# A change to a kernel

A Trainium2 kernel in Tile. Each change is traced through the code before it is run; then its result is given, and at the end why.

## The inputs

From the reference program:

~~~python
kernel_name = 'mk_xattn_seq_d1_seqx_r4_9cd3ae'
~~~

The reference program's inputs, by name, type and shape:

~~~text
x: float32 [8, 256, 512]
ctx_2048: float32 [8, 256, 512]
mask_BxS2_bf1: bool [8, 256]
L0_xattn_ln1_w: float32 [512]
L0_xattn_ln1_b: float32 [512]
L0_xattn_q_w: float32 [512, 512]
L0_xattn_q_b: float32 [512]
L0_xattn_k_w: float32 [512, 512]
L0_xattn_k_b: float32 [512]
L0_xattn_v_w: float32 [512, 512]
L0_xattn_v_b: float32 [512]
L0_xattn_cproj_w: float32 [512, 512]
L0_xattn_cproj_b: float32 [512]
L0_xattn_ln2_w: float32 [512]
L0_xattn_ln2_b: float32 [512]
L0_xattn_fc_w: float32 [512, 2048]
L0_xattn_fc_b: float32 [2048]
L0_xattn_proj_w: float32 [2048, 512]
L0_xattn_proj_b: float32 [512]
~~~

## The kernel

This version passes the check below.

~~~python
import math
from contextlib import ExitStack
import concourse.bass as bass
import concourse.tile as tile
from concourse import mybir
from concourse.bass import ts
from concourse.masks import make_identity
from concourse._compat import with_exitstack
F32 = mybir.dt.float32
U8 = mybir.dt.uint8
AF = mybir.ActivationFunctionType
ALU = mybir.AluOpType
PSUM = bass.MemoryType.PSUM
P = 128
EPS = 1e-5
FLT_MAX = 3.4028234663852886e38
@with_exitstack
def tile_xattn_block(
    ctx: ExitStack,
    tc: tile.TileContext,
    x: bass.AP,
    enc: bass.AP,
    mask: bass.AP,
    ln1_w: bass.AP,
    ln1_b: bass.AP,
    q_w: bass.AP,
    q_b: bass.AP,
    k_w: bass.AP,
    k_b: bass.AP,
    v_w: bass.AP,
    v_b: bass.AP,
    cproj_w: bass.AP,
    cproj_b: bass.AP,
    ln2_w: bass.AP,
    ln2_b: bass.AP,
    fc_w: bass.AP,
    fc_b: bass.AP,
    proj_w: bass.AP,
    proj_b: bass.AP,
    out: bass.AP,
):
    nc = tc.nc
    B, S, D = x.shape
    SK = enc.shape[1]
    INNER = fc_w.shape[1]
    HD = 32
    GB = 2
    NG = B // GB
    G = GB * S
    NT = G // P
    NC = D // P
    NQ = S // P
    NK = SK // P
    NHG = D // P
    HPG = P // HD
    NF = INNER // P
    SCALE = 1.0 / math.sqrt(HD)
    HI, HC, HF, HD2 = INNER // 2, NC // 2, NF // 2, D // 2
    UG = NHG * GB
    xf = x.rearrange("b s d -> (b s) d")
    ef = enc.rearrange("b s d -> (b s) d")
    of = out.rearrange("b s d -> (b s) d")
    const = ctx.enter_context(tc.tile_pool(name="const", bufs=1))
    wts = ctx.enter_context(tc.tile_pool(name="wts", bufs=1))
    small = ctx.enter_context(tc.tile_pool(name="small", bufs=4))
    both = ctx.enter_context(tc.tile_pool(name="both", bufs=1))
    hid_dram = [tc.dram_tile([G, D], F32, name=f"hid_dram_{g}") for g in range(NG)]
    qkv_dram = {
        (g, n): tc.dram_tile([G, D] if n == "v" else [D, G], F32, name=f"{n}_dram_{g}")
        for g in range(NG)
        for n in ("kT", "qT", "v")
    }
    att_dram = tc.dram_tile([P, NHG, G], F32, name="att_dram")
    ctx.enter_context(tc.manual_schedule(engines=None))
    ident = const.tile([P, P], F32, name="ident")
    make_identity(nc, ident)
    neg_half = const.tile([P, NT], F32, name="neg_half")
    nc.gpsimd.memset(neg_half, -0.5)
    vecs = [(ln1_w, NC), (ln1_b, NC), (q_b, NC), (k_b, NC), (v_b, NC), (ln2_w, NC), (ln2_b, NC), (fc_b, NF)]
    n_rows = sum(n for _, n in vecs)
    rows = const.tile([n_rows, P], F32, name="rows")
    cols = const.tile([P, n_rows], F32, name="cols")
    at, col_of = 0, []
    for vec, n in vecs:
        nc.gpsimd.dma_start(rows[at : at + n, :], vec.rearrange("(n p) -> n p", p=P))
        col_of.append(at)
        at += n
    c_ln1w, c_ln1b, c_qb, c_kb, c_vb, c_ln2w, c_ln2b, c_fcb = col_of
    def col(base, i):
        return cols[:, base + i : base + i + 1]
    projb = const.tile([P, D], F32, name="projb")
    QUARTERS = ("11", "12", "21", "22")
    QI = {n: i for i, n in enumerate(QUARTERS + ("s2", "s3", "s4"))}
    QI |= {"t1": 4, "t2": 5, "t4": 6}
    class Operand:
        def __init__(self, t):
            self.t = t
        def __getitem__(self, n):
            return self.t[:, QI[n]]
    def weight(name, w, f=0):
        a = Operand(wts.tile([P, 7, HC, S], F32, tag="w", bufs=4, name=name))
        step = HI if w.shape[1] > D else S
        src = w.rearrange("(c p) n -> p c n", p=P)
        for n, k, at in (("11", 0, 0), ("12", HC, 0), ("21", 0, 1), ("22", HC, 1)):
            at = f + at * step
            nc.sync.dma_start(a[n], src[:, k : k + HC, at : at + S])
        return a
    A_SUMS = (
        ("s3", "11", "21", ALU.subtract),
        ("21", "21", "22", ALU.add),
        ("s2", "21", "11", ALU.subtract),
        ("s4", "12", "s2", ALU.subtract),
    )
    B_SUMS = (
        ("t1", "12", "11", ALU.subtract),
        ("t2", "22", "t1", ALU.subtract),
        ("12", "22", "12", ALU.subtract),
        ("t4", "21", "t2", ALU.subtract),
    )
    def sum_up(eng, x, table, *which):
        for i in which:
            to, a, b, op = table[i]
            eng.tensor_tensor(x[to], x[a], x[b], op)
    def load_tiles(pool, src, tag, name):
        tiles = []
        for t in range(NT):
            xt = pool.tile([P, D], F32, tag=tag, bufs=NT, name=f"{name}_{t}")
            nc.sync.dma_start(xt, src[ts(t, P), :])
            tiles.append(xt)
        return tiles
    def group_of(x, g):
        return x[g * G : (g + 1) * G, :]
    def layer_norm(tiles, tag):
        mv = small.tile([P, NT, 2], F32, tag="mv", name=f"mv_{tag}")
        rstd = small.tile([P, NT], F32, tag="rstd", name=f"rstd_{tag}")
        def stats(t):
            st = small.tile([P, nc.vector.BN_STATS_DIM], F32, tag="st", name=f"st_{tag}_{t}")
            nc.vector.bn_stats(st, tiles[t])
            nc.vector.bn_aggr(mv[:, t, :], st)
        def roots():
            ve = small.tile([P, NT], F32, tag="ve", name=f"ve_{tag}")
            nc.gpsimd.tensor_scalar_add(ve, mv[:, :, 1], EPS)
            nc.gpsimd.tensor_tensor(rstd, ve, neg_half, ALU.pow)
        def normalise(t):
            nc.vector.tensor_scalar(
                tiles[t], tiles[t], mv[:, t, 0:1], rstd[:, t : t + 1], ALU.subtract, ALU.mult
            )
        return (
            [lambda t=t: stats(t) for t in range(NT)],
            roots,
            [lambda t=t: normalise(t) for t in range(NT)],
        )
    def turn(ps, tiles, c):
        for t, xt in enumerate(tiles):
            nc.tensor.transpose(ps[:, ts(t, P)], xt[:, ts(c, P)], ident)
    def tokens_operand(pool, tag, name):
        return Operand(pool.tile([P, 7, HC, S], F32, tag=tag, bufs=1, name=name))
    def chunk(x, c):
        j = c // HC
        return x.t[:, 2 * j : 2 * j + 2, c % HC, :]
    def halves(ps):
        return ps.rearrange("p (k s) -> p k s", k=2)
    def residual(pool, src, tag, name):
        t = pool.tile([P, NT, D], F32, tag=tag, bufs=1, name=name)
        nc.sync.dma_start(t, src.rearrange("(t p) d -> p t d", p=P))
        return t
    ys, hids, fcw = {}, {}, {}
    def load_hid(g):
        hids[g] = load_tiles(both, hid_dram[g], "xt", f"hm_{g}")
    def turn_hid(ps, g, c):
        if c == 0:
            ys[g] = tokens_operand(both, "cT", f"y_{g}")
        turn(ps, hids[g], c)
        nc.vector.tensor_scalar(
            chunk(ys[g], c), halves(ps), col(c_ln2w, c), col(c_ln2b, c), ALU.mult, ALU.add
        )
    with ExitStack() as att:
        work = att.enter_context(tc.tile_pool(name="attwork", bufs=2))
        cb = work.tile([P, D], F32, tag="cb", bufs=1, name="cb")
        ps_s = att.enter_context(tc.tile_pool(name="ps_s", bufs=4, space=PSUM))
        ps_t = att.enter_context(tc.tile_pool(name="ps_t", bufs=2, space=PSUM))
        ps_m = att.enter_context(tc.tile_pool(name="ps_m", bufs=1, space=PSUM))
        mbias, ctxT, xnT, vs, qk, probs, stats, res = ({} for _ in range(8))
        ctxs, xs, att_in, ws = {}, {}, {}, {}
        def load_mask(g):
            mu = work.tile([P, GB, SK], U8, tag="mu", name=f"mu_{g}")
            for i in range(GB):
                nc.gpsimd.dma_start(mu[:, i, :], mask[g * GB + i].partition_broadcast(P))
            mbias[g] = (mu, work.tile([P, GB, SK], F32, tag="mb", name=f"mb_{g}"))
        def make_mask(g):
            mu, mb = mbias[g]
            nc.vector.tensor_scalar(mb, mu, -1.0, FLT_MAX, ALU.add, ALU.mult)
        def turned(name):
            return ps_t.tile([P, G], F32, tag="pt", name=name)
        def turn_ctx(g):
            def piece(c):
                if c == 0:
                    ctxT[g] = tokens_operand(both, "cT", f"ctxT_{g}")
                x, h = ctxT[g], c % HC
                ps = turned(f"pct_{g}_{c}")
                turn(ps, ctxs[g], c)
                first, second = ps[:, :S], ps[:, S:]
                nc.scalar.copy(chunk(x, c), halves(ps))
                if c < HC:
                    sums = ((second, x["t1"], x["11"]),)
                else:
                    sums = (second, x["t2"], x["t1"]), (first, x["t4"], x["t2"])
                    if g:
                        sums += ((second, x["12"], x["12"]),)
                for a, to, b in sums:
                    nc.vector.tensor_tensor(to[:, h, :], a, b[:, h, :], ALU.subtract)
            return [lambda c=c: piece(c) for c in (0, 2, 1, 3)]
        def turn_x(g):
            def piece(c):
                if c == 0:
                    xnT[g] = tokens_operand(work, "xT", f"xnT_{g}")
                ps = turned(f"pxt_{g}_{c}")
                turn(ps, xs[g], c)
                nc.scalar.activation(
                    chunk(xnT[g], c), halves(ps), AF.Identity,
                    bias=col(c_ln1b, c), scale=col(c_ln1w, c),
                )
            return [lambda c=c: piece(c) for c in range(NC)]
        turns = [0]
        def strassen(name, a, b, weight_moves, made):
            at, bank, us = {}, {}, {}
            def take(n, i):
                if not at:
                    at["m"] = turns[0]
                    turns[0] ^= 1
                bank[n] = ps_m.tile([P, 2, S], F32, tag=f"m{at['m'] ^ i}", name=f"{name}_{n}")
                return bank[n]
            def product(n, w, t, first, last):
                w, t = a()[w], b()[t]
                for i in range(2):
                    for c in range(HC):
                        l, r = (t, w) if weight_moves else (w, t)
                        nc.tensor.matmul(
                            bank[n][:, i, :],
                            l[:, c, ts(i, P)],
                            r[:, c, :],
                            start=first and i == 0 and c == 0,
                            stop=last and c == HC - 1,
                            skip_group_check=True,
                        )
            def u(n):
                us[n] = work.tile([P, 2, S], F32, tag=n, bufs=1, name=f"{name}_{n}")
                return us[n]
            def p0():
                take(1, 0)
                product(1, "11", "11", True, False)
                nc.scalar.copy(u("u1"), bank[1])
            def p1():
                take(6, 1)
                product(6, "s2", "t2", True, True)
                nc.vector.tensor_tensor(u("u2"), bank[6], us["u1"], ALU.add)
            def p2():
                product(1, "12", "21", False, True)
                made("11", bank[1], None)
            def p3():
                take(7, 1)
                product(7, "s3", "12", True, False)
                nc.vector.tensor_tensor(u("u3"), bank[7], us["u2"], ALU.add)
            def p4():
                take(5, 0)
                product(5, "21", "t1", True, False)
                made("22", bank[5], us["u3"])
            def p5():
                product(7, "22", "t4", False, True)
                made("21", bank[7], us["u2"])
            def p6():
                product(5, "s4", "22", False, True)
                made("12", bank[5], us["u2"])
            return [p0, p1, p2, p3, p4, p5, p6]
        def store_quarter(g, tag, o, k, st):
            d = qkv_dram[g, tag]
            d = d[k * S : (k + 1) * S, ts(o, S)] if tag == "v" else d[o * S : (o + 1) * S, ts(k, S)]
            nc.sync.dma_start(d.rearrange("(i p) s -> p i s", p=P), st)
        def staged(g, tag, n):
            return work.tile([P, 2, S], F32, tag="st", bufs=3, name=f"st_{tag}_{g}_{n}")
        def project_qk(g, tag):
            w, base = ("k", c_kb) if tag == "kT" else ("q", c_qb)
            def made(n, bank, u):
                o, k = int(n[0]) - 1, int(n[1]) - 1
                direct = g == 0 and o == 0
                st = None if direct else staged(g, tag, n)
                for i in range(2):
                    b = col(base, 2 * o + i)
                    to = qk[g, i, tag][:, ts(k, S)] if direct else st[:, i, :]
                    if u is None:
                        nc.scalar.activation(to, bank[:, i, :], AF.Identity, bias=b, scale=1.0)
                    else:
                        nc.vector.scalar_tensor_tensor(
                            to, bank[:, i, :], b, u[:, i, :], ALU.add, ALU.add
                        )
                if not direct:
                    store_quarter(g, tag, o, k, st)
            def src():
                return (ctxT if tag == "kT" else xnT)[g]
            if g == 0:
                for i in range(2):
                    qk[g, i, tag] = work.tile([P, G], F32, tag=tag, name=f"{tag}_{g}_{i}")
            if g == 0 and tag == "kT":
                return [lambda n=n: eight(f"p{tag}_{g}", n, ws[w], src(), made) for n in QUARTERS]
            return strassen(f"p{tag}_{g}", lambda: ws[w], src, False, made)
        def eight(name, n, w, x, made):
            bank = ps_m.tile([P, 2, S], F32, tag=f"m{turns[0]}", name=f"{name}_{n}")
            turns[0] ^= 1
            for i in range(2):
                for c in range(NC):
                    nc.tensor.matmul(
                        bank[:, i, :],
                        w[f"{n[0]}{c // HC + 1}"][:, c % HC, ts(i, P)],
                        x[f"{c // HC + 1}{n[1]}"][:, c % HC, :],
                        start=i == 0 and c == 0,
                        stop=c == NC - 1,
                        skip_group_check=True,
                    )
            made(n, bank, None)
        def project_v(g):
            def made(n, bank, u):
                o, k = int(n[0]) - 1, int(n[1]) - 1
                st = staged(g, "v", n)
                if u is None:
                    nc.scalar.copy(st, bank)
                else:
                    nc.vector.tensor_tensor(st, bank, u, ALU.add)
                store_quarter(g, "v", o, k, st)
            return strassen(f"pv_{g}", lambda: ws["v"], lambda: ctxT[g], True, made)
        def load_qk(g, hg):
            for tag in ("kT", "qT"):
                t = work.tile([P, G], F32, tag=tag, name=f"{tag}_{g}_{hg}")
                nc.sync.dma_start(t, qkv_dram[g, tag][ts(hg, P), :])
                qk[g, hg, tag] = t
        def load_v(g, hg):
            t = work.tile([P, NT, P], F32, tag="v", name=f"v_{g}_{hg}")
            nc.sync.dma_start(
                t, qkv_dram[g, "v"][:, ts(hg, P)].rearrange("(t p) d -> p t d", p=P)
            )
            vs[g, hg] = t
        class Att:
            def __init__(self, g):
                self.t = work.tile([P, NHG, G], F32, tag="att", name=f"att_{g}")
                if g != 1:
                    self.sums = work.tile([P, 3, HC, S], F32, tag="as", name=f"as_{g}")
            def __getitem__(self, n):
                i = QI[n]
                if i < 4:
                    return self.t[:, i // 2 * HC : i // 2 * HC + HC, ts(i % 2, S)]
                return self.sums[:, i - 4]
        def load_res(g):
            res[g] = residual(work, group_of(xf, g), "res", f"resx_{g}")
        def bias_res(g, t):
            nc.gpsimd.tensor_tensor(res[g][:, t, :], res[g][:, t, :], cb, ALU.add)
        def project_out(g):
            def made(n, bank, u):
                o, k = int(n[0]) - 1, int(n[1]) - 1
                r = res[g][:, 2 * k : 2 * k + 2, ts(o, S)]
                if u is not None:
                    nc.gpsimd.tensor_tensor(r, r, u, ALU.add)
                nc.vector.tensor_tensor(r, bank, r, ALU.add)
                if n in ("21", "12"):
                    nc.sync.dma_start(
                        hid_dram[g][k * S : (k + 1) * S, :].rearrange("(i p) d -> p i d", p=P),
                        res[g][:, 2 * k : 2 * k + 2, :],
                    )
            return strassen(f"po_{g}", lambda: ws["c"], lambda: att_in[g], True, made)
        units = [(g, hg, b) for g in range(NG) for hg in range(NHG) for b in range(GB)]
        def scores(n):
            g, hg, b = units[n]
            qT, kT = qk[g, hg, "qT"], qk[g, hg, "kT"]
            banks = [
                ps_s.tile([P, NQ, SK], F32, tag="s", name=f"s_{n}_{j}") for j in range(HPG)
            ]
            for i in range(NQ):
                for j in range(HPG):
                    nc.tensor.matmul(
                        banks[j][:, i, :],
                        qT[j * HD : (j + 1) * HD, b * S + i * P : b * S + (i + 1) * P],
                        kT[j * HD : (j + 1) * HD, b * SK : (b + 1) * SK],
                        start=True,
                        stop=True,
                    )
            pr = work.tile([P, HPG, NQ, SK], F32, tag="pr", bufs=3, name=f"pr_{n}")
            nmax = small.tile([P, HPG, NQ], F32, tag="nmax", name=f"nmax_{n}")
            sums = small.tile([P, HPG, NQ], F32, tag="sums", name=f"sums_{n}")
            probs[n], stats[n] = pr, (banks, nmax, sums)
        def softmax(n, j):
            g, hg, b = units[n]
            pr, (banks, nmax, sums) = probs[n], stats[n]
            for i in range(NQ):
                nc.vector.tensor_tensor_reduce(
                    pr[:, j, i, :],
                    banks[j][:, i, :],
                    mbias[g][1][:, b, :],
                    scale=-SCALE,
                    scalar=FLT_MAX,
                    op0=ALU.add,
                    op1=ALU.min,
                    accum_out=nmax[:, j, i : i + 1],
                )
                nc.scalar.activation(
                    pr[:, j, i, :],
                    pr[:, j, i, :],
                    AF.Exp,
                    bias=nmax[:, j, i : i + 1],
                    scale=-1.0,
                    accum_out=sums[:, j, i : i + 1],
                )
        def divide(n):
            pr, (_, _, sums) = probs[n], stats.pop(n)
            rsum = small.tile([P, HPG, NQ], F32, tag="rsum", name=f"rsum_{n}")
            nc.vector.reciprocal(rsum, sums)
            for j in range(HPG):
                nc.gpsimd.tensor_tensor(
                    pr[:, j],
                    pr[:, j],
                    rsum[:, j, :, None].to_broadcast([P, NQ, SK]),
                    ALU.mult,
                )
        pts = {}
        def turn_probs(n, j):
            ps = ps_t.tile([P, NK, S], F32, tag="pt", name=f"ppt_{n}_{j}")
            for kc in range(NK):
                for i in range(NQ):
                    nc.tensor.transpose(ps[:, kc, ts(i, P)], probs[n][:, j, i, ts(kc, P)], ident)
            pt = work.tile([P, NK, S], F32, tag="pt", bufs=4, name=f"pt_{n}_{j}")
            if j % 2 == 0:
                nc.vector.tensor_copy(pt, ps)
            else:
                nc.scalar.copy(pt, ps)
            pts[n, j] = pt
        def attend(n):
            g, hg, b = units[n]
            if hg == 0 and b == 0:
                att_in[g] = Att(g)
            av = ps_t.tile([P, S], F32, tag="pt", name=f"av_{n}")
            for kc in range(NK):
                for j in range(HPG):
                    nc.tensor.matmul(
                        av[j * HD : (j + 1) * HD, :],
                        vs[g, hg][:, b * NK + kc, ts(j, HD)],
                        pts[n, j][:, kc, :],
                        start=(kc == 0),
                        stop=(kc == NK - 1),
                    )
            x, h, bias = att_in[g], hg % HC, col(c_vb, hg)
            nc.vector.tensor_scalar_add(x.t[:, hg, ts(b, S)], av, bias)
            if b == 0 or g == 1:
                return
            for to, a in (("t1", "11"),) if hg < HC else (("t2", "t1"), ("12", "12")):
                nc.vector.scalar_tensor_tensor(
                    x[to][:, h, :], av, bias, x[a][:, h, :], ALU.add, ALU.subtract
                )
            if hg >= HC:
                nc.vector.tensor_tensor(
                    x["t4"][:, h, :], x["21"][:, h, :], x["t2"][:, h, :], ALU.subtract
                )
        between = {(g, u, i): [] for g in range(NG) for u in range(UG) for i in range(2)}
        aside = {(g, u, i): [] for g in range(NG) for u in range(UG) for i in range(4)}
        def put(g, u, first, second):
            between[g, u, 0] += first
            between[g, u, 1] += second
        def begin(g, u, i, f, *args):
            aside[g, u, i].append(lambda: f(*args))
        def spread(g, places, pieces):
            for i, f in enumerate(pieces):
                begin(g, *places[min(i, len(places) - 1)], f)
        norms = {}
        def start_norm(g, tiles, tag):
            norms[tag] = layer_norm(tiles[g], f"{tag}{g}")
        def norm_part(tag, i, t):
            part = norms[tag][i]
            (part if t is None else part[t])()
        def load_ctx(g):
            ctxs[g] = load_tiles(work, group_of(ef, g), "ctx", f"ctx_{g}")
        def load_x(g):
            xs[g] = load_tiles(both, group_of(xf, g), "xt", f"x_{g}")
        def spill_att(g):
            nc.sync.dma_start(att_dram, att_in[g].t)
        def reload_att(g):
            att_in[g] = tokens_operand(work, "xT", f"att_in_{g}")
            for c in range(NC):
                nc.sync.dma_start(chunk(att_in[g], c), halves(att_dram[:, c, :]))
        def norm_over(g, tiles, of_, tag, places):
            begin(g, *places[0], start_norm, of_, tiles, tag)
            parts = [(0, t) for t in range(NT)] + [(1, None)] + [(2, t) for t in range(NT)]
            spread(g, places, [lambda i=i, t=t: norm_part(tag, i, t) for i, t in parts])
        V, GP = nc.vector, nc.gpsimd
        def sums_at(of_, g, places):
            spread(places[0][0], [p[1:] for p in places], [
                lambda i=i: sum_up(V, of_[g], B_SUMS, i) for i in range(4)
            ])
        def bias_at(of_, g, places):
            spread(g, places, [lambda t=t: bias_res(of_, t) for t in range(NT)])
        ALL = (0, 1, 2, 3)
        def share(g, pieces, plan):
            pieces = list(pieces)
            for u, i, n in plan:
                between[g, u, i] += pieces[:n]
                del pieces[:n]
            assert not pieces
        for g in range(NG - 1):
            work_of = [project_qk(g + 1, "kT"), project_qk(g + 1, "qT"), project_v(g + 1)]
            ns = (
                ((1, 2), (1, 2), (1, 1), (1, 2), (1, 2), (1, 2), (1, 2), (1, 0)),
                ((0, 2), (2, 2), (2, 2), (2, 2), (2, 1), (2, 2), (2, 2), (2, 1)),
                ((0, 1), (1, 2), (1, 2), (1, 3), (1, 2), (1, 2), (1, 1), (1, 1)),
            )[g]
            if g == 1:
                work_of.insert(2, project_out(0))
            share(g, sum(work_of, []), [(u, i, n) for u in range(UG) for i, n in enumerate(ns[u])])
            tx = turn_x(g + 1)
            between[g, 1, 0] += tx[:2]
            between[g, 1, 1] += tx[2:]
            if g + 2 < NG:
                tt = turn_ctx(g + 2)
                if g == 0:
                    between[g, 7, 0] += tt[:1]
                    between[g, 7, 1] += tt[1:2]
                else:
                    between[g, 7, 1] += tt[:2]
                between[g + 1, 0, 0] += tt[2:3]
                between[g + 1, 0, 1] += tt[3:]
                begin(g, 1, 3, load_ctx, g + 2)
                begin(g, 2, 3, load_x, g + 2)
                norm_over(
                    g, xs, g + 2, "a", [(5, 1), (5, 2), (6, 1), (6, 2), (6, 3), (7, 1), (7, 1), (7, 2), (7, 2)]
                )
            sums_at(xnT, g + 1, [(g, 1, 2), (g, 1, 2), (g, 2, 1), (g, 2, 1)])
            begin(g, 0, 3, load_mask, g + 1)
            begin(g, 5, 1, make_mask, g + 1)
            begin(g, 4, 3, load_qk, g + 1, 0)
            begin(g, 5, 3, load_qk, g + 1, 1)
            begin(g, 7, 3, load_v, g + 1, 0)
            begin(g, 7, 3, load_qk, g + 1, 2)
        for g in range(NG):
            begin(g, 1, 3, load_qk, g, 3)
            for hg in range(1, NHG):
                begin(g, 2 * hg - 2, 3, load_v, g, hg)
        spread(0, [(u, 1) for u in range(4)], [lambda i=i: sum_up(V, ws["c"], A_SUMS, i) for i in ALL])
        g = 1
        begin(g, 1, 3, load_res, 0)
        bias_at(0, g, [(2, 1), (2, 2), (3, 1), (3, 2)])
        g = 2
        begin(g, 0, 3, spill_att, 1)
        begin(g, 5, 3, reload_att, 1)
        sums_at(att_in, 1, [(g, 6, 1), (g, 6, 2), (g, 7, 1), (g, 7, 2)])
        begin(g, 5, 3, load_res, 1)
        bias_at(1, g, [(6, 2), (6, 3), (7, 2), (7, 3)])
        g = NG - 1
        share(g, project_out(1), [(0, 0, 1), (0, 1, 2), (1, 0, 1), (1, 1, 1), (2, 0, 1), (2, 1, 1)])
        share(g, project_out(2), [(3, 0, 1), (3, 1, 1), (4, 0, 1), (4, 1, 1), (5, 0, 1), (5, 1, 1), (6, 0, 1)])
        begin(g, 2, 3, load_res, 2)
        bias_at(2, g, [(3, 1), (3, 2), (4, 1), (4, 2)])
        begin(g, 6, 3, load_res, 3)
        bias_at(3, g, [(7, 1), (7, 2), (7, 3), (7, 3)])
        begin(g, 0, 0, load_hid, 0)
        norm_over(
            g, hids, 0, "m", [(1, 1), (1, 2), (2, 1), (2, 2), (2, 3), (3, 1), (3, 2), (4, 1), (4, 2)]
        )
        def th(c):
            turn_hid(turned(f"pyt_0_{c}"), 0, c)
        for c, (u, i) in enumerate(((5, 1), (6, 1), (7, 0), (7, 1))):
            between[g, u, i].append(lambda c=c: th(c))
        def load_fc(q):
            fcw[q] = weight(f"fcw_{q}", fc_w, q * S)
        def sum_fc(q, *which):
            sum_up(V, fcw[q], A_SUMS, *which)
        for q in range(3):
            begin(g, 0, 3, load_fc, q)
        spread(g, [(5, 1), (5, 2), (6, 1), (6, 2)], [lambda i=i: sum_fc(0, i) for i in range(4)])
        def run(pieces):
            for p in pieces:
                p()
        load_mask(0)
        load_ctx(0)
        ws["k"] = weight("kw", k_w)
        load_x(0)
        make_mask(0)
        ws["q"] = weight("qw", q_w)
        ws["v"] = weight("vw", v_w)
        nc.gpsimd.dma_start(cb, cproj_b.partition_broadcast(P))
        nc.gpsimd.dma_start(projb, proj_b.partition_broadcast(P))
        run(turn_ctx(0))
        ps = turned("ps_cols")
        nc.tensor.transpose(ps[:, :n_rows], rows, ident[:n_rows, :n_rows])
        nc.vector.tensor_copy(cols, ps[:, :n_rows])
        k, q, v, tx = project_qk(0, "kT"), project_qk(0, "qT"), project_v(0), turn_x(0)
        seen, roots, normalise = layer_norm(xs[0], "a0")
        load_ctx(1)
        ws["c"] = weight("cw", cproj_w)
        run([k[0], *seen, roots, k[1], *normalise])
        sum_up(V, ws["q"], A_SUMS, *ALL)
        run([k[2], *tx])
        load_x(1)
        sum_up(V, xnT[0], B_SUMS, 0, 1)
        run(k[3:])
        sum_up(V, xnT[0], B_SUMS, 2, 3)
        seen, roots, normalise = layer_norm(xs[1], "a1")
        for i in range(4):
            run(q[i : i + 1])
            sum_up(V, ws["v"], A_SUMS, i)
        for i in range(3):
            run([q[4 + i], seen[i]])
        run([v[0], seen[3], roots])
        sum_up(V, ctxT[0], B_SUMS, 2)
        scores(0)
        for j in range(HPG):
            softmax(0, j)
        make = [lambda i=i: sum_up(V, ws["k"], A_SUMS, i) for i in range(4)]
        run([v[1], *normalise[:2], v[2]])
        divide(0)
        run([v[3], *normalise[2:]])
        scores(1)
        for j in range(HPG):
            softmax(1, j)
        tt = turn_ctx(1)
        run([v[4], *make[:2], v[5], v[6], tt[0], *make[2:], *tt[1:]])
        divide(1)
        load_v(0, 0)
        load_qk(0, 2)
        for n, (g, hg, b) in enumerate(units):
            u = hg * GB + b
            ahead = n + 2 < len(units)
            if ahead:
                scores(n + 2)
                softmax(n + 2, 0)
            run(aside[g, u, 0])
            turn_probs(n, 0)
            turn_probs(n, 1)
            if ahead:
                softmax(n + 2, 1)
            run(between[g, u, 0])
            if ahead:
                softmax(n + 2, 2)
            turn_probs(n, 2)
            turn_probs(n, 3)
            run(aside[g, u, 1])
            if ahead:
                softmax(n + 2, 3)
            run(between[g, u, 1])
            run(aside[g, u, 2])
            attend(n)
            if ahead:
                divide(n + 2)
            run(aside[g, u, 3])
        o = project_out(3)
        for i in ALL:
            sum_up(V, ys[0], B_SUMS, i)
            run(o[i : i + 1])
        run(o[4:])
        load_fc(3)
    with ExitStack() as mlp:
        wpool = mlp.enter_context(tc.tile_pool(name="mlpw", bufs=1, reuse_waits="tile"))
        work = mlp.enter_context(tc.tile_pool(name="mlpwork", bufs=2, reuse_waits="tile"))
        ps_f = mlp.enter_context(
            tc.tile_pool(name="ps_f", bufs=1, space=PSUM, reuse_waits="tile")
        )
        ps_m = mlp.enter_context(
            tc.tile_pool(name="ps_mm", bufs=2, space=PSUM, reuse_waits="tile")
        )
        pw = {
            n: wpool.tile([P, HF, HD2], F32, name=f"pw_{n}")
            for n in ("11", "12", "21", "22", "t1", "t2", "t4")
        }
        def mm(ps, lhsT, rhs, first, last):
            nc.tensor.matmul(ps, lhsT, rhs, start=first, stop=last, skip_group_check=True)
        for n, f, d in (("11", 0, 0), ("12", 0, HD2), ("22", HF, HD2), ("21", HF, 0)):
            nc.sync.dma_start(
                pw[n], proj_w.rearrange("(c p) n -> p c n", p=P)[:, f : f + HF, d : d + HD2]
            )
        def sum_pw(i):
            to, a, b = (("t1", "12", "11"), ("t2", "22", "t1"), ("12", "22", "12"), ("t4", "21", "t2"))[i]
            nc.vector.tensor_tensor(pw[to], pw[a], pw[b], ALU.subtract)
        for g in range(NG):
            y = ys[g]
            h = {
                n: [
                    work.tile([P, 2, S], F32, tag=f"h{n}", bufs=HF // 2, name=f"h{n}_{g}_{q}")
                    for q in range(HF // 2)
                ]
                for n in ("11", "12", "21", "22", "s3")
            }
            def fc(bank, w, b, q, first, last):
                for i in range(2):
                    for c in range(HC):
                        mm(
                            bank[:, i, :],
                            fcw[q][w][:, c, ts(i, P)],
                            y[b][:, c, :],
                            first and i == 0 and c == 0,
                            last and c == HC - 1,
                        )
            for q in range(HF // 2):
                bank = {
                    n: ps_f.tile([P, 2, S], F32, tag=f"f{n}", name=f"pf{n}_{g}_{q}") for n in (1, 6, 7, 5)
                }
                u1 = work.tile([P, 2, S], F32, tag="u1", bufs=1, name=f"u1_{g}_{q}")
                u2 = work.tile([P, 2, S], F32, tag="u2", bufs=2, name=f"u2_{g}_{q}")
                u3 = work.tile([P, 2, S], F32, tag="u3", bufs=1, name=f"u3_{g}_{q}")
                def gelu(n, half, src):
                    for i in range(2):
                        nc.scalar.activation(
                            h[n][q][:, i, :],
                            src[:, i, :],
                            AF.Gelu_apprx_tanh,
                            bias=col(c_fcb, half * HF + 2 * q + i),
                            scale=1.0,
                        )
                ahead = g == 0 and q + 1 < HF // 2
                fc(bank[1], "11", "11", q, True, False)
                if ahead:
                    sum_fc(q + 1, 0, 1)
                nc.scalar.copy(u1, bank[1])
                fc(bank[6], "s2", "t2", q, True, True)
                nc.vector.tensor_tensor(u2, bank[6], u1, ALU.add)
                fc(bank[7], "s3", "12", q, True, False)
                nc.vector.tensor_tensor(u3, bank[7], u2, ALU.add)
                fc(bank[5], "21", "t1", q, True, False)
                nc.vector.tensor_tensor(h["22"][q], bank[5], u3, ALU.add)
                fc(bank[1], "12", "21", q, False, True)
                gelu("11", 0, bank[1])
                gelu("22", 1, h["22"][q])
                fc(bank[7], "22", "t4", q, False, True)
                nc.vector.tensor_tensor(h["12"][q], bank[7], u2, ALU.add)
                if ahead:
                    sum_fc(q + 1, 2, 3)
                gelu("12", 1, h["12"][q])
                fc(bank[5], "s4", "22", q, False, True)
                nc.vector.tensor_tensor(h["21"][q], bank[5], u2, ALU.add)
                gelu("21", 0, h["21"][q])
                nc.gpsimd.tensor_tensor(h["s3"][q], h["11"][q], h["21"][q], ALU.subtract)
                nc.gpsimd.tensor_tensor(h["21"][q], h["21"][q], h["22"][q], ALU.add)
                if g == 0:
                    sum_pw(q)
                if q == 0:
                    ht = residual(work, hid_dram[g], "resm", f"resm_{g}")
                    nc.gpsimd.tensor_tensor(
                        ht, ht, projb[:, None, :].to_broadcast([P, NT, D]), ALU.add
                    )
                    if g + 1 < NG:
                        load_hid(g + 1)
            if g + 1 < NG:
                seen, roots, normalise = layer_norm(hids[g + 1], f"m{g + 1}")
                for f in (*seen, roots, *normalise):
                    f()
            bank = {
                n: ps_f.tile([P, 2, HD2], F32, tag=f"f{n}", name=f"py{n}_{g}") for n in (1, 6, 7, 5)
            }
            def out_quarter(b, k):
                return ht[:, 2 * b : 2 * b + 2, ts(k, HD2)]
            def proj(bank, a, w, first, last):
                for i in range(2):
                    for p in range(HF):
                        mm(
                            bank[:, i, :],
                            h[a][p // 2][:, p % 2, ts(i, P)],
                            pw[w][:, p, :],
                            first and i == 0 and p == 0,
                            last and p == HF - 1,
                        )
            def store(b):
                for i in range(2):
                    r = g * NT + 2 * b + i
                    nc.sync.dma_start(of[ts(r, P), :], ht[:, 2 * b + i, :])
            def turn_next(c):
                if g + 1 < NG:
                    ps = ps_m.tile([P, G], F32, tag="mm", name=f"pyt_{g + 1}_{c}")
                    turn_hid(ps, g + 1, c)
            u1 = work.tile([P, 2, HD2], F32, tag="u1", bufs=1, name=f"v1_{g}")
            u2 = work.tile([P, 2, HD2], F32, tag="u2", bufs=2, name=f"v2_{g}")
            u3 = work.tile([P, 2, HD2], F32, tag="u3", bufs=1, name=f"v3_{g}")
            proj(bank[1], "11", "11", True, False)
            nc.scalar.copy(u1, bank[1])
            for q in range(HF // 2):
                nc.gpsimd.tensor_tensor(h["11"][q], h["21"][q], h["11"][q], ALU.subtract)
            proj(bank[7], "s3", "12", True, False)
            turn_next(0)
            turn_next(1)
            proj(bank[1], "12", "21", False, True)
            o = out_quarter(0, 0)
            nc.vector.tensor_tensor(o, bank[1], o, ALU.add)
            for q in range(HF // 2):
                nc.gpsimd.tensor_tensor(h["12"][q], h["12"][q], h["11"][q], ALU.subtract)
            turn_next(2)
            turn_next(3)
            proj(bank[6], "11", "t2", True, True)
            nc.vector.tensor_tensor(u2, bank[6], u1, ALU.add)
            nc.vector.tensor_tensor(u3, bank[7], u2, ALU.add)
            for b, k, u in ((1, 1, u3), (1, 0, u2), (0, 1, u2)):
                o = out_quarter(b, k)
                nc.gpsimd.tensor_tensor(o, o, u, ALU.add)
            if g + 1 < NG:
                sum_up(nc.vector, ys[g + 1], B_SUMS, 0, 1, 2, 3)
            proj(bank[5], "21", "t1", True, False)
            o = out_quarter(1, 1)
            nc.vector.tensor_tensor(o, bank[5], o, ALU.add)
            proj(bank[7], "22", "t4", False, True)
            o = out_quarter(1, 0)
            nc.vector.tensor_tensor(o, bank[7], o, ALU.add)
            store(1)
            proj(bank[5], "12", "22", False, True)
            o = out_quarter(0, 1)
            nc.vector.tensor_tensor(o, bank[5], o, ALU.add)
            store(0)
_L = "L0_xattn_"
_INS = ["x", "ctx_2048", "mask_BxS2_bf1"] + [
    _L + n
    for n in (
        "ln1_w", "ln1_b", "q_w", "q_b", "k_w", "k_b", "v_w", "v_b", "cproj_w", "cproj_b",
        "ln2_w", "ln2_b", "fc_w", "fc_b", "proj_w", "proj_b",
    )
]
_OUTS = [((8, 256, 512), "float32")]
def kernel(**inputs):
    import numpy as _np
    import concourse.bacc as _bacc
    import concourse.tile as _tile
    from concourse import mybir as _mybir
    from concourse.bass_utils import run_bass_kernel_spmd as _run
    nc = _bacc.Bacc("TRN2", target_bir_lowering=False, num_devices=1)
    arrays, args = {}, []
    for name in _INS:
        a = _np.ascontiguousarray(inputs[name])
        if a.dtype == _np.bool_:
            a = a.view(_np.uint8)
        arrays[f"in_{name}_dram"] = a
        args.append(
            nc.dram_tensor(
                f"in_{name}_dram", a.shape, _mybir.dt.from_np(a.dtype), kind="ExternalInput"
            ).ap()
        )
    for i, (shape, dtype) in enumerate(_OUTS):
        dt = _mybir.dt.from_np(_np.dtype(dtype))
        args.append(nc.dram_tensor(f"out_{i}_dram", shape, dt, kind="ExternalOutput").ap())
    with _tile.TileContext(nc) as tc:
        tile_xattn_block(tc, *args)
    r = _run(nc, [arrays], core_ids=[0])
    got = tuple(r.results[0][f"out_{i}_dram"] for i in range(len(_OUTS)))
    return got[0]
~~~

## The check

Each version is built for the chip and then run in the instruction-level simulator with its race detector on. The run must end, and the outputs must be finite and agree with the reference within bounds. A version can fail by a data race, a semaphore race, a deadlock, NaN or inf, wrong values, a read of memory that it has not written, or a refusal by the build. The simulator fills memory that was never written with NaN and refuses most reads of bytes that still belong to an earlier tile. Tile gives a tile its slot at its first write; tiles of one tag take their slots in the order in which the code first writes them, while other ready work may be reordered; a deadlock over slots is found when the kernel is built.

## Change 1, to the kernel above

~~~diff
--- before.py
+++ after.py
@@ -181,17 +181,21 @@
         ps_t = att.enter_context(tc.tile_pool(name="ps_t", bufs=2, space=PSUM))
         ps_m = att.enter_context(tc.tile_pool(name="ps_m", bufs=1, space=PSUM))
         mbias, ctxT, xnT, vs, qk, probs, stats, res = ({} for _ in range(8))
-        ctxs, xs, att_in, ws = {}, {}, {}, {}
+        ctxs, xs, att_in, ws, pts = {}, {}, {}, {}, {}
         def load_mask(g):
             mu = work.tile([P, GB, SK], U8, tag="mu", name=f"mu_{g}")
             for i in range(GB):
-                nc.gpsimd.dma_start(mu[:, i, :], mask[g * GB + i].partition_broadcast(P))
+                nc.sync.dma_start(mu[:, i, :], mask[g * GB + i].partition_broadcast(P))
             mbias[g] = (mu, work.tile([P, GB, SK], F32, tag="mb", name=f"mb_{g}"))
         def make_mask(g):
             mu, mb = mbias[g]
             nc.vector.tensor_scalar(mb, mu, -1.0, FLT_MAX, ALU.add, ALU.mult)
+        places = [0]
         def turned(name):
-            return ps_t.tile([P, G], F32, tag="pt", name=name)
+            places[0] += 1
+            if places[0] % 2 and not pts:
+                return ps_t.tile([P, G], F32, tag="pt", name=name)
+            return ps_s.tile([P, G], F32, tag="s", name=name)
         def turn_ctx(g):
             def piece(c):
                 if c == 0:
@@ -200,10 +204,12 @@
                 ps = turned(f"pct_{g}_{c}")
                 turn(ps, ctxs[g], c)
                 first, second = ps[:, :S], ps[:, S:]
-                nc.scalar.copy(chunk(x, c), halves(ps))
                 if c < HC:
+                    nc.vector.tensor_copy(x["11"][:, h, :], first)
+                    nc.scalar.copy(x["12"][:, h, :], second)
                     sums = ((second, x["t1"], x["11"]),)
                 else:
+                    nc.scalar.copy(chunk(x, c), halves(ps))
                     sums = (second, x["t2"], x["t1"]), (first, x["t4"], x["t2"])
                     if g:
                         sums += ((second, x["12"], x["12"]),)
@@ -216,12 +222,17 @@
                     xnT[g] = tokens_operand(work, "xT", f"xnT_{g}")
                 ps = turned(f"pxt_{g}_{c}")
                 turn(ps, xs[g], c)
-                nc.scalar.activation(
-                    chunk(xnT[g], c), halves(ps), AF.Identity,
-                    bias=col(c_ln1b, c), scale=col(c_ln1w, c),
-                )
+                if g == 0 and c % 2:
+                    nc.vector.tensor_scalar(
+                        chunk(xnT[g], c), halves(ps), col(c_ln1w, c), col(c_ln1b, c), ALU.mult, ALU.add
+                    )
+                else:
+                    nc.scalar.activation(
+                        chunk(xnT[g], c), halves(ps), AF.Identity,
+                        bias=col(c_ln1b, c), scale=col(c_ln1w, c),
+                    )
             return [lambda c=c: piece(c) for c in range(NC)]
-        turns = [0]
+        turns, later = [0], []
         def strassen(name, a, b, weight_moves, made):
             at, bank, us = {}, {}, {}
             def take(n, i):
@@ -356,10 +367,16 @@
             def made(n, bank, u):
                 o, k = int(n[0]) - 1, int(n[1]) - 1
                 r = res[g][:, 2 * k : 2 * k + 2, ts(o, S)]
-                if u is not None:
-                    nc.gpsimd.tensor_tensor(r, r, u, ALU.add)
-                nc.vector.tensor_tensor(r, bank, r, ALU.add)
-                if n in ("21", "12"):
+                st = staged(g, "o", n)
+                if u is None:
+                    nc.scalar.copy(st, bank)
+                else:
+                    nc.vector.tensor_tensor(st, bank, u, ALU.add)
+                nc.gpsimd.tensor_tensor(r, r, st, ALU.add)
+                if n == "12":
+                    later.append(lambda: store_hid(g))
+            def store_hid(g):
+                for k in range(2):
                     nc.sync.dma_start(
                         hid_dram[g][k * S : (k + 1) * S, :].rearrange("(i p) d -> p i d", p=P),
                         res[g][:, 2 * k : 2 * k + 2, :],
@@ -418,7 +435,6 @@
                     rsum[:, j, :, None].to_broadcast([P, NQ, SK]),
                     ALU.mult,
                 )
-        pts = {}
         def turn_probs(n, j):
             ps = ps_t.tile([P, NK, S], F32, tag="pt", name=f"ppt_{n}_{j}")
             for kc in range(NK):
@@ -446,15 +462,15 @@
                     )
             x, h, bias = att_in[g], hg % HC, col(c_vb, hg)
             nc.vector.tensor_scalar_add(x.t[:, hg, ts(b, S)], av, bias)
-            if b == 0 or g == 1:
-                return
-            for to, a in (("t1", "11"),) if hg < HC else (("t2", "t1"), ("12", "12")):
-                nc.vector.scalar_tensor_tensor(
-                    x[to][:, h, :], av, bias, x[a][:, h, :], ALU.add, ALU.subtract
-                )
-            if hg >= HC:
+        def sum_att(g, hg):
+            x, h = att_in[g], hg % HC
+            for to, a, b in (
+                (("t1", "12", "11"),)
+                if hg < HC
+                else (("t2", "22", "t1"), ("12", "22", "12"), ("t4", "21", "t2"))
+            ):
                 nc.vector.tensor_tensor(
-                    x["t4"][:, h, :], x["21"][:, h, :], x["t2"][:, h, :], ALU.subtract
+                    x[to][:, h, :], x[a][:, h, :], x[b][:, h, :], ALU.subtract
                 )
         between = {(g, u, i): [] for g in range(NG) for u in range(UG) for i in range(2)}
         aside = {(g, u, i): [] for g in range(NG) for u in range(UG) for i in range(4)}
@@ -504,30 +520,30 @@
             work_of = [project_qk(g + 1, "kT"), project_qk(g + 1, "qT"), project_v(g + 1)]
             ns = (
                 ((1, 2), (1, 2), (1, 1), (1, 2), (1, 2), (1, 2), (1, 2), (1, 0)),
-                ((0, 2), (2, 2), (2, 2), (2, 2), (2, 1), (2, 2), (2, 2), (2, 1)),
+                ((0, 1), (2, 2), (2, 2), (2, 2), (2, 2), (2, 2), (2, 1), (2, 2)),
                 ((0, 1), (1, 2), (1, 2), (1, 3), (1, 2), (1, 2), (1, 1), (1, 1)),
             )[g]
             if g == 1:
                 work_of.insert(2, project_out(0))
             share(g, sum(work_of, []), [(u, i, n) for u in range(UG) for i, n in enumerate(ns[u])])
             tx = turn_x(g + 1)
-            between[g, 1, 0] += tx[:2]
-            between[g, 1, 1] += tx[2:]
+            if g == 0:
+                between[g, 0, 1] += tx[:2]
+                between[g, 1, 1] += tx[2:]
+                sums_at(xnT, g + 1, [(g, 1, 2), (g, 1, 2), (g, 2, 1), (g, 2, 1)])
             if g + 2 < NG:
+                tx = turn_x(g + 2)
+                between[g, 5, 1] += tx[:2]
+                between[g, 6, 1] += tx[2:]
+                sums_at(xnT, g + 2, [(g, 6, 2), (g, 7, 1), (g, 7, 1), (g, 7, 2)])
                 tt = turn_ctx(g + 2)
-                if g == 0:
-                    between[g, 7, 0] += tt[:1]
-                    between[g, 7, 1] += tt[1:2]
-                else:
-                    between[g, 7, 1] += tt[:2]
-                between[g + 1, 0, 0] += tt[2:3]
-                between[g + 1, 0, 1] += tt[3:]
+                between[g, 7, 1] += tt[:2]
+                between[g + 1, 0, 1] += tt[2:]
                 begin(g, 1, 3, load_ctx, g + 2)
-                begin(g, 2, 3, load_x, g + 2)
+                begin(g, 1 if g == 0 else 0, 3, load_x, g + 2)
                 norm_over(
-                    g, xs, g + 2, "a", [(5, 1), (5, 2), (6, 1), (6, 2), (6, 3), (7, 1), (7, 1), (7, 2), (7, 2)]
+                    g, xs, g + 2, "a", [(2, 1), (2, 2), (3, 1), (3, 2), (3, 3), (4, 1), (4, 1), (4, 2), (4, 2)]
                 )
-            sums_at(xnT, g + 1, [(g, 1, 2), (g, 1, 2), (g, 2, 1), (g, 2, 1)])
             begin(g, 0, 3, load_mask, g + 1)
             begin(g, 5, 1, make_mask, g + 1)
             begin(g, 4, 3, load_qk, g + 1, 0)
@@ -538,6 +554,10 @@
             begin(g, 1, 3, load_qk, g, 3)
             for hg in range(1, NHG):
                 begin(g, 2 * hg - 2, 3, load_v, g, hg)
+                if g != 1:
+                    begin(g, 2 * hg, 1, sum_att, g, hg - 1)
+            if g != 1 and g + 1 < NG:
+                begin(g + 1, 0, 1, sum_att, g, NHG - 1)
         spread(0, [(u, 1) for u in range(4)], [lambda i=i: sum_up(V, ws["c"], A_SUMS, i) for i in ALL])
         g = 1
         begin(g, 1, 3, load_res, 0)
@@ -561,7 +581,7 @@
         )
         def th(c):
             turn_hid(turned(f"pyt_0_{c}"), 0, c)
-        for c, (u, i) in enumerate(((5, 1), (6, 1), (7, 0), (7, 1))):
+        for c, (u, i) in enumerate(((5, 1), (6, 1), (7, 1), (7, 1))):
             between[g, u, i].append(lambda c=c: th(c))
         def load_fc(q):
             fcw[q] = weight(f"fcw_{q}", fc_w, q * S)
@@ -569,54 +589,57 @@
             sum_up(V, fcw[q], A_SUMS, *which)
         for q in range(3):
             begin(g, 0, 3, load_fc, q)
-        spread(g, [(5, 1), (5, 2), (6, 1), (6, 2)], [lambda i=i: sum_fc(0, i) for i in range(4)])
+        spread(
+            g,
+            [(u, i) for u in range(3, 7) for i in (1, 2)],
+            [lambda q=q, i=i: sum_fc(q, i) for q in range(2) for i in ALL],
+        )
         def run(pieces):
             for p in pieces:
                 p()
-        load_mask(0)
         load_ctx(0)
         ws["k"] = weight("kw", k_w)
         load_x(0)
-        make_mask(0)
         ws["q"] = weight("qw", q_w)
+        load_mask(0)
         ws["v"] = weight("vw", v_w)
-        nc.gpsimd.dma_start(cb, cproj_b.partition_broadcast(P))
-        nc.gpsimd.dma_start(projb, proj_b.partition_broadcast(P))
+        for to, vec in ((cb, cproj_b), (projb, proj_b)):
+            nc.sync.dma_start(to, vec.partition_broadcast(P))
         run(turn_ctx(0))
+        load_ctx(1)
+        ws["c"] = weight("cw", cproj_w)
+        k, q, v, tx = project_qk(0, "kT"), project_qk(0, "qT"), project_v(0), turn_x(0)
         ps = turned("ps_cols")
         nc.tensor.transpose(ps[:, :n_rows], rows, ident[:n_rows, :n_rows])
         nc.vector.tensor_copy(cols, ps[:, :n_rows])
-        k, q, v, tx = project_qk(0, "kT"), project_qk(0, "qT"), project_v(0), turn_x(0)
         seen, roots, normalise = layer_norm(xs[0], "a0")
-        load_ctx(1)
-        ws["c"] = weight("cw", cproj_w)
         run([k[0], *seen, roots, k[1], *normalise])
         sum_up(V, ws["q"], A_SUMS, *ALL)
+        make_mask(0)
         run([k[2], *tx])
         load_x(1)
         sum_up(V, xnT[0], B_SUMS, 0, 1)
         run(k[3:])
         sum_up(V, xnT[0], B_SUMS, 2, 3)
+        sum_up(V, ws["v"], A_SUMS, *ALL)
+        run(q[:1])
+        sum_up(V, ctxT[0], B_SUMS, 2)
         seen, roots, normalise = layer_norm(xs[1], "a1")
         for i in range(4):
-            run(q[i : i + 1])
-            sum_up(V, ws["v"], A_SUMS, i)
-        for i in range(3):
-            run([q[4 + i], seen[i]])
-        run([v[0], seen[3], roots])
-        sum_up(V, ctxT[0], B_SUMS, 2)
+            run(q[i + 1 : i + 2])
+            sum_up(V, ws["k"], A_SUMS, i)
+        run([q[5], seen[0], q[6], seen[1], v[0]])
         scores(0)
         for j in range(HPG):
             softmax(0, j)
-        make = [lambda i=i: sum_up(V, ws["k"], A_SUMS, i) for i in range(4)]
-        run([v[1], *normalise[:2], v[2]])
+            run(v[1 + j : 2 + j])
         divide(0)
-        run([v[3], *normalise[2:]])
+        run([seen[2]])
         scores(1)
         for j in range(HPG):
             softmax(1, j)
-        tt = turn_ctx(1)
-        run([v[4], *make[:2], v[5], v[6], tt[0], *make[2:], *tt[1:]])
+            run(v[5 + j : 6 + j])
+        run([seen[3], roots, *turn_ctx(1), *normalise])
         divide(1)
         load_v(0, 0)
         load_qk(0, 2)
@@ -645,11 +668,15 @@
             if ahead:
                 divide(n + 2)
             run(aside[g, u, 3])
+            run(later)
+            later.clear()
         o = project_out(3)
+        sum_att(3, NHG - 1)
         for i in ALL:
+            run(o[i : i + 1])
             sum_up(V, ys[0], B_SUMS, i)
-            run(o[i : i + 1])
         run(o[4:])
+        run(later)
         load_fc(3)
     with ExitStack() as mlp:
         wpool = mlp.enter_context(tc.tile_pool(name="mlpw", bufs=1, reuse_waits="tile"))
@@ -708,10 +735,8 @@
                             bias=col(c_fcb, half * HF + 2 * q + i),
                             scale=1.0,
                         )
-                ahead = g == 0 and q + 1 < HF // 2
+                ahead = g == 0 and 1 < q + 2 < HF // 2
                 fc(bank[1], "11", "11", q, True, False)
-                if ahead:
-                    sum_fc(q + 1, 0, 1)
                 nc.scalar.copy(u1, bank[1])
                 fc(bank[6], "s2", "t2", q, True, True)
                 nc.vector.tensor_tensor(u2, bank[6], u1, ALU.add)
@@ -719,13 +744,15 @@
                 nc.vector.tensor_tensor(u3, bank[7], u2, ALU.add)
                 fc(bank[5], "21", "t1", q, True, False)
                 nc.vector.tensor_tensor(h["22"][q], bank[5], u3, ALU.add)
+                if ahead:
+                    sum_fc(q + 2, 0, 1)
                 fc(bank[1], "12", "21", q, False, True)
                 gelu("11", 0, bank[1])
                 gelu("22", 1, h["22"][q])
                 fc(bank[7], "22", "t4", q, False, True)
                 nc.vector.tensor_tensor(h["12"][q], bank[7], u2, ALU.add)
                 if ahead:
-                    sum_fc(q + 1, 2, 3)
+                    sum_fc(q + 2, 2, 3)
                 gelu("12", 1, h["12"][q])
                 fc(bank[5], "s4", "22", q, False, True)
                 nc.vector.tensor_tensor(h["21"][q], bank[5], u2, ALU.add)
~~~

### Trace

1. What the diff touches, in order.
   - `pts` moves up, and `load_mask` moves to the sync queue.
   - `turned` alternates between `ps_t` tag "pt" (2 banks) and `ps_s` tag "s" (4 banks), and uses only "s" once `pts` is non-empty.
   - `turn_ctx` splits the first-half copy over Vector and Scalar. `turn_x` uses Vector for odd c of group 0.
   - `later` is a new list. `project_out` stages through tag "st" (3 slots) and defers `store_hid`.
   - `attend` loses its sums, and `sum_att` is added.
   - The `ns[1]` counts, the `turn_x`/`turn_ctx`/`load_x` units and the `norm_over` units move.
   - One `th` call moves, `sum_fc` now spreads q=0 and q=1, the prologue is reordered, and the unit loop ends with `run(later)`.
   - The MLP uses `sum_fc(q + 2, ...)`.

2. Banks. With D=512, S=256 and G=512, a turned tile is 512 x 4 B = 2 KiB per partition, one bank, the same as a score tile `[P, 2, 256]`. PSUM holds 4 "s" + 2 "pt" + m0 + m1 = 8 banks. Could a turned "s" tile wait on a score bank that is read only later? In the loop every `turned` call sits in a `between[..., 1]` list: (0,0), (0,1), (g,5), (g,6), (g,7), (g+1,0), and `th` at 5, 6, 7, 7. That list runs after `softmax(n + 2, 3)`, so all four score banks have had their reads issued. In the prologue `*turn_ctx(1)` follows the four `softmax(1, j)`. No cycle here.

3. `turn_ctx`. For c=0, `chunk` covers indices 0 and 1 at h=0. The two new copies write "11" from `first` and "12" from `second`, the same bytes as before. Then t1 = second - "11", written by Vector just before. Piece order (0, 2, 1, 3) gives t1 before t2 for each h. Both engines read one PSUM tile, and Tile orders same-bank pairs. The Trainium skill makes simultaneous Scalar and Vector reads of one bank a collision, so that ordering is needed, and it applies because both accesses are to one tensor.

4. Prologue. `eight` reads raw `ws["k"]` and raw `ctxT[0]["12"]`. The last such read is `run(k[3:])`; `sum_up(V, ctxT[0], B_SUMS, 2)` and the `ws["k"]` sums follow it. All `ws["v"]` sums precede `v[0]`. q runs as q[0], then q[1..4], q[5], q[6]. v runs as v[0], v[1..4], v[5], v[6], and the last two slices are empty. `cols` is written before `k[0]` and `tx` read it. `make_mask(0)` precedes `softmax(0, 0)`. seen[0..3], roots and normalise all occur before unit 0's `turn_x(1)`. All writers come first.

5. `xT` has one slot. Is xnT[g+1] consumed before (g,5,1), where xnT[g+2] is first written?
   - g=0: pieces after each unit are 3, 6, 8, 11, 14, and the last qT piece is the 14th, at u4.
   - g=1: the new row sums to 1+4+4+4+4+4+3+4 = 28 = 4 x 7, with cumulative 1, 5, 9, 13, 17. qT ends at u4.
   - g=2: 1, 4, 7, 11, 14, before `reload_att` at (2,5,3).
   
   The slot is free each time.

6. `cT` has one slot. For g=0 v ends at (7,0) and ctxT[2] starts at (7,1). For g=1 the two last v pieces and `tt[:2]` share between[1,7,1], with `share` appended first. `tt[2:]` enters between[g+1,0,1] one iteration ahead of k p0. `xt`: load_x(2) at (0,1,3) follows `tx[2:]` at (0,1,1), and load_x(3) at (1,0,3) follows turn_x(2) at (0,6,1). Normalise ends at (4,2), before (5,1).

7. `sum_att`. Head group hg-1 is attended in units 2hg-2 and 2hg-1, and its sums run at unit 2hg. The last runs at (g+1,0,1), or before `o` for group 3. "12"-"11", "22"-t1, "22"-"12" and "21"-t2 match the removed arithmetic. po_0 starts at index 14 (u4 of group 1) and po_2 at (3,3,0), both later.

8. `project_out` now stages bank+u into `st`, and GpSimd adds SBUF to SBUF, which is legal. The removed lines stored hid inside `made`, at "21" and "12". The store now goes through `later.append(lambda: store_hid(g))` at "12", the last piece p6, and is issued by
   `run(aside[g, u, 3])` / `run(later)`.
   So anything in aside[g,u,3] of the same unit precedes the store. Does any such entry reuse the "res" slot, which has `bufs=1`?

9. Group by group.
   - po_0: pieces 15 to 21 end at (1,5), and load_res(1) is at (2,5,3). That is a group later, so it is clear.
   - po_1: shares (0,0,1), (0,1,2), (1,0,1), (1,1,1), (2,0,1), (2,1,1) give 7 pieces, so p6 runs in between[3,2,1] and queues store_hid(1).
   - `begin(g, 2, 3, load_res, 2)` with g=3 is in aside[3,2,3]. The issue order in unit 2 of group 3 is therefore p6, then load of resx_2, then store_hid(1), which reads resx_1.

10. Consequence. resx_2's first write needs the only "res" slot. resx_1 holds it until all its accessors are done, among them the two store DMAs. Those stores are `nc.sync.dma_start`, and load_res is also `nc.sync.dma_start` through `residual`, ahead of them on the same queue. The load waits for the stores, and the stores stand behind the load. Before the change the stores were issued inside `made`, ahead of aside[3,2,3], so this wait did not close on itself.

11. Can reordering open the cycle? If the store counted as ready work it might move ahead of the blocked load. The code enters `tc.manual_schedule(engines=None)` before all of this, which reads as keeping the written order; its exact effect is not printed. In written order the cycle is certain.

12. The pattern repeats. po_2 has 7 pieces ending at (6,0,1), and load_res(3) is in aside[3,6,3], again ahead of `run(later)`. po_3 is followed by `run(later)` with no later "res" tile.

13. Remaining places. `sum_fc` for q=0 and 1 runs at units 3 to 6 of group 3, after the loads at (3,0,3). In the MLP q=0 sums 2 and q=1 sums 3, each a trip early. uint8 broadcast loads on sync carry no cast. These hold.

14. Weighing. The arithmetic and the other slots hold. The one fault is the single "res" slot: load_res(2) is issued ahead of the last read of resx_1 on the same sync queue. With written order kept, a slot deadlock found at build is the forecast. The doubt is whether the scheduler may lift the ready store over the load.

Verdict before the run: it deadlocks (chance of passing: 24 in 100).

### Result

The version deadlocked.

~~~text
DeadlockException: Deadlock detected!
Tile resx_2_3579 (needed by I-3580, InstDMACopy from kernel.py::165) is waiting for a slot of tag 'res' of pool 'attwork' (bufs=1); all of that tag's slots are held by resx_1_3055.
If the tiles on a line above must be live at the same time, raise bufs= for their tag or give some of them another tag.
  line 864, in kernel: with _tile.TileContext(nc) as tc:
~~~

## Trying a fix

Steps 9 and 10: `resx_2` waits for the one `res` slot, held by `resx_1`, whose deferred stores follow the load. The repair must issue `later` before `aside[g, u, 3]`; that also mends `load_res(3)` of step 12 and keeps the deferral.

~~~diff
--- before.py
+++ after.py
@@ -668,7 +668,7 @@
             if ahead:
                 divide(n + 2)
-            run(aside[g, u, 3])
             run(later)
             later.clear()
+            run(aside[g, u, 3])
         o = project_out(3)
         sum_att(3, NHG - 1)
~~~

In units 2 and 6 of group 3 the two stores now precede the next residual load, so the slot's last readers are already issued. They wait only for GpSimd additions issued earlier in the unit, and those need no later DMA. No tile or count is added. Recounts of the `xT`, `cT`, `xt`, `st` and `w` orders show no second cycle; a fault hidden in the reordered prologue or the shared banks remains the doubt. Chance of passing: 88 in 100.

The patched version passed the check.

The run confirms that stores issued before `run(aside[g, u, 3])` let the build finish and every checked value agree; the patched version was not run on a chip. The patch cures the fault and keeps the deferral, giving up only the stores' place behind that unit's loads. The forecast's "must" is too strong: moving `load_res` 2 and 3 to `aside[3, 3, 0]` and `aside[3, 7, 0]`, still ahead of their `bias_at` additions, would also order them. The forecast's "only for GpSimd additions issued earlier in the unit" is false: po_1's additions fall in units 0, 1 and 2, po_2's in 4, 5 and 6.

## Why change 1 failed

A tile of a `bufs=1` tag keeps its slot until its last use, so on one in-order queue that use must be issued before the next tile's first write. The rule comes from slot allocation when the kernel is built. Before the change, the removed `if n in ("21", "12"):` issued the stores inside `made`, ahead of the unit's last list.

On a chip. The build stops while the instructions are being ordered, so no program exists and nothing reaches a chip.

The trace in hindsight. Steps 8 to 10 decided it, and they hold.

Step 11 rested on an unprinted effect, that of `tc.manual_schedule(engines=None)`. The failing run settles that doubt for this pair: the store was not lifted over the load.

Step 12's second place recounts correctly, though the failing build did not report it. The patched version does not have it, since the same swap orders those stores first too. The checks of steps 2 and 5 to 7 agree with the patched version, which keeps those lines.

To carry over. When a change defers the last use of a tile to a later list, compare where that list is run with the first write of the tile that takes its slot: the next tile of the tag with `bufs=1`, the next or a later one with more slots. Where both stand on one queue whose written order is kept, the use must be issued before the write.
